# Segment sums accumulated in one PSUM bank with a single add per pair, and relation weights computed on the Vector engine alone

A Trainium2 kernel in raw Bass, reviewed for correctness before it was run.

## The reference

~~~python
import numpy as np
import jax
import jax.numpy as jnp
def _softmax(x, axis=-1):
    return jax.nn.softmax(x, axis=axis)
def _gelu(x):
    return jax.nn.gelu(x, approximate=True)
def _silu(x):
    return jax.nn.silu(x)
def _sigmoid(x):
    return jax.nn.sigmoid(x)
def _layernorm(x, axis=-1, eps=1e-05):
    m = jnp.mean(x, axis=axis, keepdims=True)
    v = jnp.var(x, axis=axis, keepdims=True)
    return (x - m) / jnp.sqrt(v + eps)
def _scatter_add(tgt, idx, src, axis=0):
    return tgt.at[idx].add(src)
def _segment_sum(src, seg, n):
    return jax.ops.segment_sum(src, seg, n)
kernel_name = 'mk_gnn_resnorm_d4_gnn_r8_b7263a'
def setup_inputs(seed: int=0):
    np.random.seed(seed)
    _w = jnp.asarray
    def _rec_inputs():
        import jax
        import jax.numpy as jnp
        _gk = jax.random.key(seed)
        x = -0.000202 + 1 * jax.random.normal(jax.random.fold_in(_gk, 1), (6250, 128), jnp.float32)
        src = jax.random.randint(jax.random.fold_in(_gk, 2), (200000,), 0, 6250, jnp.int32)
        dst = jnp.minimum((6250 * jax.random.uniform(jax.random.fold_in(_gk, 3), (200000,)) ** 2.0).astype(jnp.int32), 49999)
        _o = jnp.argsort(dst, stable=True)
        src = src[_o]
        dst = dst[_o]
        edge_attr_64 = jax.random.uniform(jax.random.fold_in(_gk, 12), (200000, 64), jnp.float32, 0.0, 1)
        edge_type_40 = jax.random.randint(jax.random.fold_in(_gk, 14), (200000,), 0, 40, jnp.int32)
        edge_weight = jax.random.uniform(jax.random.fold_in(_gk, 15), (200000,), jnp.float32, 0.0, 0.999998)
        return (x, src, dst, edge_attr_64, edge_type_40, edge_weight)
    x, src, dst, edge_attr_64, edge_type_40, edge_weight = _rec_inputs()
    def _L0_gnn_setup():
        import jax, jax.numpy as jnp
        import numpy as np
        N_NODES = 6250
        N_EDGES = 200000
        IN_FEAT = 128
        OUT_FEAT = 128
        NUM_RELS = 40
        key = jax.random.key(seed)
        ks = jax.random.split(key, 8)
        h = jax.random.normal(ks[0], (N_NODES, IN_FEAT), dtype=jnp.float32)
        W = jax.random.normal(ks[1], (OUT_FEAT, IN_FEAT), dtype=jnp.float32) / np.sqrt(IN_FEAT)
        attn_w = jax.random.normal(ks[2], (1, 2 * OUT_FEAT), dtype=jnp.float32) / np.sqrt(2 * OUT_FEAT)
        rel_emb = jax.random.normal(ks[3], (NUM_RELS, 1), dtype=jnp.float32)
        rel_emb = rel_emb.at[0].set(0.0)
        stdv = 1.0 / np.sqrt(OUT_FEAT)
        bias_w = jax.random.uniform(ks[4], (OUT_FEAT,), minval=-stdv, maxval=stdv, dtype=jnp.float32)
        src = jax.random.randint(ks[5], (N_EDGES,), 0, N_NODES, dtype=jnp.int32)
        dst = jax.random.randint(ks[6], (N_EDGES,), 0, N_NODES, dtype=jnp.int32)
        etype = jax.random.randint(ks[7], (N_EDGES,), 0, NUM_RELS, dtype=jnp.int32)
        return {'h': h, 'W': W, 'attn_w': attn_w, 'rel_emb': rel_emb, 'bias_w': bias_w, 'src': src, 'dst': dst, 'etype': etype}
    _L0_gnn_all = _L0_gnn_setup()
    _L0_gnn_in = {k: v for k, v in _L0_gnn_all.items() if k in ('W', 'attn_w', 'rel_emb', 'bias_w')}
    del _L0_gnn_all
    def _L1_gnn_setup():
        import jax, jax.numpy as jnp
        import numpy as np
        N_NODES = 6250
        N_EDGES = 100000
        DIM_IN = 128
        DIM_OUT = 128
        key = jax.random.key(seed)
        k1, k2, k3, k4 = jax.random.split(key, 4)
        node_feature = jax.random.normal(k1, (N_NODES, DIM_IN), dtype=jnp.float32)
        edge_index = jax.random.randint(k2, (2, N_EDGES), 0, N_NODES, dtype=jnp.int64)
        W_l = jax.random.normal(k3, (DIM_OUT, DIM_IN), dtype=jnp.float32) * (1.0 / np.sqrt(DIM_IN))
        W_r = jax.random.normal(k4, (DIM_OUT, DIM_IN), dtype=jnp.float32) * (1.0 / np.sqrt(DIM_IN))
        return {'node_feature': node_feature, 'edge_index': edge_index, 'W_l': W_l, 'W_r': W_r}
    _L1_gnn_all = _L1_gnn_setup()
    _L1_gnn_in = {k: v for k, v in _L1_gnn_all.items() if k in ('W_l', 'W_r')}
    del _L1_gnn_all
    def _L2_gnn_setup():
        import jax, jax.numpy as jnp
        import numpy as np
        N_NODES = 12500
        N_EDGES = 80000
        D_IN = 128
        HIDDEN = 128
        OUT = 128
        def _graph_conv(x, src, dst, w, W_rel, b_rel, W_root, n_nodes):
            msg = x[src] * w[:, None]
            agg = jax.ops.segment_sum(msg, dst, num_segments=n_nodes)
            return agg @ W_rel.T + b_rel + x @ W_root.T
        key = jax.random.key(seed)
        ks = jax.random.split(key, 16)
        x = jax.random.normal(ks[0], (N_NODES, D_IN), dtype=jnp.float32)
        edge_index = jax.random.randint(ks[1], (2, N_EDGES), 0, N_NODES, dtype=jnp.int64)
        edge_weight = jax.random.uniform(ks[2], (N_EDGES,), dtype=jnp.float32)
        def lin(k, fan_in, fan_out):
            s = 1.0 / np.sqrt(fan_in)
            return jax.random.uniform(k, (fan_out, fan_in), minval=-s, maxval=s, dtype=jnp.float32)
        params = {'W_rel1': lin(ks[3], D_IN, HIDDEN), 'b_rel1': jnp.zeros((HIDDEN,), jnp.float32), 'W_root1': lin(ks[4], D_IN, HIDDEN), 'W_rel2': lin(ks[5], HIDDEN, HIDDEN), 'b_rel2': jnp.zeros((HIDDEN,), jnp.float32), 'W_root2': lin(ks[6], HIDDEN, HIDDEN), 'W_rel3': lin(ks[7], HIDDEN, OUT), 'b_rel3': jnp.zeros((OUT,), jnp.float32), 'W_root3': lin(ks[8], HIDDEN, OUT)}
        return {'x': x, 'edge_index': edge_index, 'edge_weight': edge_weight, **params}
    _L2_gnn_all = _L2_gnn_setup()
    _L2_gnn_in = {k: v for k, v in _L2_gnn_all.items() if k in ('W_rel1', 'b_rel1', 'W_root1', 'W_rel2', 'b_rel2', 'W_root2', 'W_rel3', 'b_rel3', 'W_root3')}
    del _L2_gnn_all
    def _L3_gnn_setup():
        import jax, jax.numpy as jnp
        import numpy as np
        N_NODES = 5000
        N_EDGES = 80000
        IN_CH = 128
        OUT_CH = 128
        NUM_RBF = 64
        key = jax.random.key(seed)
        ks = jax.random.split(key, 8)
        x = jax.random.normal(ks[0], (N_NODES, IN_CH), dtype=jnp.float32)
        edge_index = jax.random.randint(ks[1], (2, N_EDGES), 0, N_NODES, dtype=jnp.int64)
        edge_rbf = jax.random.uniform(ks[2], (N_EDGES, NUM_RBF), dtype=jnp.float32)
        s1 = 1.0 / np.sqrt(NUM_RBF)
        s2 = 1.0 / np.sqrt(OUT_CH)
        sl = 1.0 / np.sqrt(IN_CH)
        W1 = jax.random.normal(ks[3], (NUM_RBF, OUT_CH), dtype=jnp.float32) * s1
        b1 = jnp.zeros((OUT_CH,), dtype=jnp.float32)
        W2 = jax.random.normal(ks[4], (OUT_CH, OUT_CH), dtype=jnp.float32) * s2
        b2 = jnp.zeros((OUT_CH,), dtype=jnp.float32)
        Wl = jax.random.normal(ks[5], (IN_CH, OUT_CH), dtype=jnp.float32) * sl
        bl = jnp.zeros((OUT_CH,), dtype=jnp.float32)
        return {'x': x, 'edge_index': edge_index, 'edge_rbf': edge_rbf, 'W1': W1, 'b1': b1, 'W2': W2, 'b2': b2, 'Wl': Wl, 'bl': bl}
    _L3_gnn_all = _L3_gnn_setup()
    _L3_gnn_in = {k: v for k, v in _L3_gnn_all.items() if k in ('W1', 'b1', 'W2', 'b2', 'Wl', 'bl')}
    del _L3_gnn_all
    return {'x': x, 'src': src, 'dst': dst, 'edge_attr_64': edge_attr_64, 'edge_type_40': edge_type_40, 'edge_weight': edge_weight, 'L0_gnn_W': _L0_gnn_in['W'], 'L0_gnn_attn_w': _L0_gnn_in['attn_w'], 'L0_gnn_rel_emb': _L0_gnn_in['rel_emb'], 'L0_gnn_bias_w': _L0_gnn_in['bias_w'], 'L1_gnn_W_l': _L1_gnn_in['W_l'], 'L1_gnn_W_r': _L1_gnn_in['W_r'], 'L2_gnn_W_rel1': _L2_gnn_in['W_rel1'], 'L2_gnn_b_rel1': _L2_gnn_in['b_rel1'], 'L2_gnn_W_root1': _L2_gnn_in['W_root1'], 'L2_gnn_W_rel2': _L2_gnn_in['W_rel2'], 'L2_gnn_b_rel2': _L2_gnn_in['b_rel2'], 'L2_gnn_W_root2': _L2_gnn_in['W_root2'], 'L2_gnn_W_rel3': _L2_gnn_in['W_rel3'], 'L2_gnn_b_rel3': _L2_gnn_in['b_rel3'], 'L2_gnn_W_root3': _L2_gnn_in['W_root3'], 'L3_gnn_W1': _L3_gnn_in['W1'], 'L3_gnn_b1': _L3_gnn_in['b1'], 'L3_gnn_W2': _L3_gnn_in['W2'], 'L3_gnn_b2': _L3_gnn_in['b2'], 'L3_gnn_Wl': _L3_gnn_in['Wl'], 'L3_gnn_bl': _L3_gnn_in['bl']}
def reference(x, src, dst, edge_attr_64, edge_type_40, edge_weight, L0_gnn_W, L0_gnn_attn_w, L0_gnn_rel_emb, L0_gnn_bias_w, L1_gnn_W_l, L1_gnn_W_r, L2_gnn_W_rel1, L2_gnn_b_rel1, L2_gnn_W_root1, L2_gnn_W_rel2, L2_gnn_b_rel2, L2_gnn_W_root2, L2_gnn_W_rel3, L2_gnn_b_rel3, L2_gnn_W_root3, L3_gnn_W1, L3_gnn_b1, L3_gnn_W2, L3_gnn_b2, L3_gnn_Wl, L3_gnn_bl):
    import jax
    import jax.numpy as jnp
    def _L0_gnn_ref(h, W, attn_w, rel_emb, bias_w, src, dst, etype):
        import jax, jax.numpy as jnp
        import numpy as np
        N_NODES = 6250
        N_EDGES = 200000
        IN_FEAT = 128
        OUT_FEAT = 128
        NUM_RELS = 40
        n = h.shape[0]
        out_feat = W.shape[0]
        z = h @ W.T
        w1 = attn_w[0, :out_feat]
        w2 = attn_w[0, out_feat:]
        s_src = z @ w1
        s_dst = z @ w2
        e = jax.nn.leaky_relu(s_src[src] + s_dst[dst], negative_slope=0.01)
        rel_alpha = rel_emb[etype, 0]
        m = jax.ops.segment_max(e, dst, num_segments=n)
        num = jnp.exp(e - m[dst])
        den = jax.ops.segment_sum(num, dst, num_segments=n)
        alpha = num / den[dst]
        w_e = (rel_alpha * alpha)[:, None]
        h_agg = jax.ops.segment_sum(w_e * z[src], dst, num_segments=n)
        return h_agg + bias_w
    def _L1_gnn_ref(node_feature, edge_index, W_l, W_r):
        import jax, jax.numpy as jnp
        import numpy as np
        N_NODES = 6250
        N_EDGES = 100000
        DIM_IN = 128
        DIM_OUT = 128
        n = node_feature.shape[0]
        src = edge_index[0]
        dst = edge_index[1]
        msgs = node_feature[src]
        summed = jax.ops.segment_sum(msgs, dst, num_segments=n)
        deg = jax.ops.segment_sum(jnp.ones((msgs.shape[0],), dtype=node_feature.dtype), dst, num_segments=n)
        aggr = summed / jnp.maximum(deg, 1.0)[:, None]
        return aggr @ W_l.T + node_feature @ W_r.T
    def _L2_gnn_ref(x, edge_index, edge_weight, W_rel1, b_rel1, W_root1, W_rel2, b_rel2, W_root2, W_rel3, b_rel3, W_root3):
        import jax, jax.numpy as jnp
        import numpy as np
        N_NODES = 12500
        N_EDGES = 80000
        D_IN = 128
        HIDDEN = 128
        OUT = 128
        def _graph_conv(x, src, dst, w, W_rel, b_rel, W_root, n_nodes):
            msg = x[src] * w[:, None]
            agg = jax.ops.segment_sum(msg, dst, num_segments=n_nodes)
            return agg @ W_rel.T + b_rel + x @ W_root.T
        src, dst = (edge_index[0], edge_index[1])
        n = x.shape[0]
        h = jax.nn.relu(_graph_conv(x, src, dst, edge_weight, W_rel1, b_rel1, W_root1, n))
        h = jax.nn.relu(_graph_conv(h, src, dst, edge_weight, W_rel2, b_rel2, W_root2, n))
        h = _graph_conv(h, src, dst, edge_weight, W_rel3, b_rel3, W_root3, n)
        return h
    def _L3_gnn_ref(x, edge_index, edge_rbf, W1, b1, W2, b2, Wl, bl):
        import jax, jax.numpy as jnp
        import numpy as np
        N_NODES = 5000
        N_EDGES = 80000
        IN_CH = 128
        OUT_CH = 128
        NUM_RBF = 64
        weight = jnp.maximum(edge_rbf @ W1 + b1, 0.0) @ W2 + b2
        h = x @ Wl + bl
        row, col = (edge_index[0], edge_index[1])
        msg = h[col] * weight
        out = jax.ops.segment_sum(msg, row, num_segments=x.shape[0])
        return out
    edge_index = jnp.stack([src, dst])
    x = _layernorm(x + _L0_gnn_ref(x, L0_gnn_W, L0_gnn_attn_w, L0_gnn_rel_emb, L0_gnn_bias_w, src, dst, edge_type_40), axis=-1)
    x = _layernorm(x + _L1_gnn_ref(x, edge_index, L1_gnn_W_l, L1_gnn_W_r), axis=-1)
    x = _layernorm(x + _L2_gnn_ref(x, edge_index, edge_weight, L2_gnn_W_rel1, L2_gnn_b_rel1, L2_gnn_W_root1, L2_gnn_W_rel2, L2_gnn_b_rel2, L2_gnn_W_root2, L2_gnn_W_rel3, L2_gnn_b_rel3, L2_gnn_W_root3), axis=-1)
    x = _layernorm(x + _L3_gnn_ref(x, edge_index, edge_attr_64, L3_gnn_W1, L3_gnn_b1, L3_gnn_W2, L3_gnn_b2, L3_gnn_Wl, L3_gnn_bl), axis=-1)
    return x
_drawn_inputs = setup_inputs
def setup_inputs(seed=0):
    import zlib
    import numpy as np
    out = dict(_drawn_inputs(seed))
    spreads = {'L2_gnn_b_rel1': (0.0, 0.1),
     'L2_gnn_b_rel2': (0.0, 0.1),
     'L2_gnn_b_rel3': (0.0, 0.1),
     'L3_gnn_b1': (0.0, 0.1),
     'L3_gnn_b2': (0.0, 0.1),
     'L3_gnn_bl': (0.0, 0.1)}
    factors = {}
    for name, (base, spread) in spreads.items():
        noise = np.random.default_rng([zlib.crc32(name.encode()), seed]).standard_normal(out[name].shape)
        drawn = base * np.exp(spread * noise) if base else spread * noise
        out[name] = jnp.asarray(drawn.astype(out[name].dtype))
    for name, factor in factors.items():
        out[name] = (out[name] * factor).astype(out[name].dtype)
    return out
~~~

## The kernel before

This version passed the check below.

Parts that the change does not touch are left out, as marked.

~~~python
from contextlib import ExitStack
import concourse.bass as bass
import concourse.mybir as mybir
from concourse.alu_op_type import AluOpType as ALU
P = 128
F = 128
N_NODES = 6250
N_EDGES = 200000
N_RELS = 40
N_RBF = 64
NB = -(-N_NODES // P)
NP_ = NB * P
TILES = 8
GE = TILES * P
NG = -(-N_EDGES // GE)
EP = NG * GE
SLOTS = 4
TURNS = NG // SLOTS
PAD_NODE = NP_ - 1
assert NG % SLOTS == 0 and TURNS == NB and PAD_NODE >= N_NODES
HG = NG // 2
ZW = F + 4
S_SRC, S_DST, S_PARTS = F, F + 1, 2 * (F + 2)
PARTS = 4
MW = F + 1
HUGE = 3.0e38
TINY = 1.0e-30
EPS = 1.0e-5
SLOPE = 0.01
C_IDENT, C_TRI, C_ONES, C_NODE, C_GROUP = 0, P, 2 * P, 3 * P, 3 * P + NB
C_SPREAD = C_GROUP + 2
C_WIDTH = C_SPREAD + GE
FAR = 2.0 ** 51
# ... lines 34 to 37 left out
AX = mybir.AxisListType.X
ACT = mybir.ActivationFunctionType
def build_program(nc, T, out):
    ctx = ExitStack()
    with ctx:
        def sb(name, shape, dt=f32):
            return ctx.enter_context(nc.sbuf_tensor(name, shape, dt))
        live = []
        def sem(name):
            live.append(nc.alloc_semaphore(name=name))
            return live[-1]
        def release_semaphores():
            with nc.Block() as block:
                @block.gpsimd
                def _(e):
                    nc.clear_and_free_semaphores(list(live))
                    e.drain()
            live.clear()
        def dram(name, shape, dt=f32):
            return nc.dram_tensor(name, shape, dt, kind="Internal").ap()
# ... lines 58 to 69 left out
        W = {n: sb("w_" + n, [P, F + 2 if n == "L0_gnn_Wt" else F]) for n in names}
        attn = sb("attn", [P, 2])
        bias_names = ["L0_gnn_bias_w", "L2_gnn_b_rel1", "L2_gnn_b_rel2", "L2_gnn_b_rel3", "L3_gnn_b2", "L3_gnn_bl"]
        bias = {n: sb("b_" + n, [P, F]) for n in bias_names}
        b1_col = sb("b1_col", [P, 1])
        rel_row = sb("rel_row", [P, N_RELS])
        src_i = sb("src_i", [P, NG * TILES], i32)
        dst_weight = sb("dst_weight", [P, 2 * NG * TILES])
        dst_f, weight = dst_weight[:, 0:NG * TILES], dst_weight[:, NG * TILES:2 * NG * TILES]
        type_f = sb("type_f", [P, NG * TILES])
        pos = type_f
        pos_i = sb("pos_i", [P, NG * TILES], i32)
        X = sb("X", [P, NB * F])
        A = sb("A", [P, NB * ZW])
        H = sb("H", [P, NB * F])
        src_block, mask, cum, rel = (H[:, k * NG * TILES:(k + 1) * NG * TILES] for k in range(4))
        rows = sb("rows", [P, SLOTS, TILES, ZW])
        idx = sb("idx", [P, SLOTS, TILES], i32)
        onehot = sb("onehot", [P, TILES, P])
        onehot_t = sb("onehot_t", [P, GE])
        dst_bc = sb("dst_bc", [P, 2, GE], i32)
        table_dst = sb("table_dst", [1, 2 * NG], i32)
        table_src = sb("table_src", [1, 2 * NG], i32)
        small = sb("small", [P, 64])
        tot = sb("tot", [P, NB])
        base = sb("base", [P, NB])
        start_of = sb("start_of", [P, NB])
        end_of = sb("end_of", [P, NB])
        stats = sb("stats", [P, NB, 6])
        mv = sb("mv", [P, NB, 2])
        rstd = sb("rstd", [P, NB])
        tT = sb("tT", [P, 2, 2 * P])
        one_f = sb("one_f", [P, 1])
        one_col = sb("one_col", [P, 1], bf16)
        wide, wide2, wide4 = (ctx.enter_context(nc.psum_tensor(n, [P, GE], f32)) for n in ("wide", "wide2", "wide4"))
        bank = [w[:, h * 512:(h + 1) * 512] for w in (wide, wide2, wide4) for h in range(2)]
        bank += [ctx.enter_context(nc.psum_tensor(f"bank{k}", [P, 512], f32)) for k in (6, 7)]
        def A_(w):
            return A[:, 0:NB * w].rearrange("p (b f) -> p b f", f=w)
        Xv = X[:, :].rearrange("p (b f) -> p b f", f=F)
        z_table = dram("z_table", (NP_, ZW))
        x_tables = [dram(f"x_table{k}", (NP_, F)) for k in range(4)]
        sorted_rows = dram("sorted_rows", (EP, MW))
        range_dst = dram("range_dst", (NG, 2), i32)
        range_src = dram("range_src", (NG, 2), i32)
        s_small, s_edge, s_iota, s_w = sem("s_small"), sem("s_edge"), sem("s_iota"), sem("s_w")
        s_gd, s_rng, s_rng_out, s_rng_in = sem("s_gd"), sem("s_rng"), sem("s_rng_out"), sem("s_rng_in")
        n_w = [0]
        gd = onehot[:, :, :].rearrange("p a b -> p (a b)").bitcast(i32)
        with nc.Block() as block:
            @block.sync
            def _(e):
                e.dma_start(consts[:, :], T["consts"][:, 0:C_SPREAD]).then_inc(s_small, 16)
                e.dma_start(onehot_t[0:PARTS * TILES, :], T["consts"][0:PARTS * TILES, C_SPREAD:C_WIDTH]
                            ).then_inc(s_small, 16)
                e.dma_start(src_i[:, :], T["src_c"]).then_inc(s_edge, 16)
                e.dma_start(dst_bc[:, 0, 0:GE], T["dst_row"][0:P, :]).then_inc(s_gd, 16)
                e.dma_start(dst_bc[0:NG - P, 1, 0:GE], T["dst_row"][P:NG, :]).then_inc(s_gd, 16)
                e.dma_start(X[:, :].rearrange("p (b f) -> p b f", f=F),
                            T["x"].rearrange("(b p) f -> p b f", p=P)).then_inc(s_edge, 16)
                e.dma_start(weight[:, :], T["weight_c"]).then_inc(s_edge, 16)
                e.dma_start(iota[:, :], T["iota"].to_broadcast([P, NP_])).then_inc(s_iota, 16)
                e.wait_ge(s_rng, 1)
                e.dma_start(range_dst[0:P, :], small[:, 4:6].bitcast(i32)).then_inc(s_rng_out, 16)
                e.dma_start(range_dst[P:NG, :], small[0:NG - P, 6:8].bitcast(i32)).then_inc(s_rng_out, 16)
                e.wait_ge(s_rng_out, 32)
                e.dma_start(table_dst[:, :], range_dst.rearrange("(a g) c -> a (g c)", a=1)).then_inc(s_rng_in, 16)
                e.wait_ge(s_rng_in, 16)
                e.wait_ge(s_iota, 16)
            @block.scalar
            def _(e):
                e.dma_start(dst_f[:, :].bitcast(i32), T["dst_c"]).then_inc(s_edge, 16)
                e.dma_start(type_f[:, :].bitcast(i32), T["type_c"]).then_inc(s_edge, 16)
                for n in names:
                    e.dma_start(W[n][:, 0:F], T[n]).then_inc(s_w, 16)
                    n_w[0] += 16
                e.dma_start(attn[:, :], T["attn"]).then_inc(s_w, 16)
                e.dma_start(b1_col[:, :], T["b1_col"]).then_inc(s_w, 16)
                e.dma_start(rel_row[:, :], T["rel_row"].to_broadcast([P, N_RELS])).then_inc(s_w, 16)
                n_w[0] += 48
                for n in bias_names:
# ... lines 151 to 154 left out
            def _(e):
# ... lines 156 to 165 left out
                for c, rows_ in ((0, P), (1, NG - P)):
                    e.tensor_scalar(small[0:rows_, 2 * c + 1:2 * c + 2], small[0:rows_, 2 * c + 1:2 * c + 2],
                                    float(P), None, ALU.add)
                e.drain()
                for c, rows_ in ((0, P), (1, NG - P)):
                    e.tensor_copy(small[0:rows_, 8 + 2 * c:10 + 2 * c].bitcast(i32), small[0:rows_, 2 * c:2 * c + 2])
                e.drain()
                for c, rows_ in ((0, P), (1, NG - P)):
                    ins = e.tensor_scalar(small[0:rows_, 4 + 2 * c:6 + 2 * c].bitcast(i32),
                                          small[0:rows_, 8 + 2 * c:10 + 2 * c].bitcast(i32), 7, None,
                                          ALU.arith_shift_right)
                ins.then_inc(s_rng, 1)
                e.wait_ge(s_edge, 80)
                e.tensor_copy(dst_f[:, :], dst_f[:, :].bitcast(i32))
                e.tensor_copy(type_f[:, :], type_f[:, :].bitcast(i32))
                e.tensor_scalar(pos_i[:, :], src_i[:, :], 7, None, ALU.arith_shift_right)
                e.drain()
                e.tensor_copy(src_block[:, :], pos_i[:, :])
                e.drain()
        def node_products(tag, parts, w_out, finish, store=None):
            s_t, s_tc, s_o, s_f = sem(tag + "_t"), sem(tag + "_tc"), sem(tag + "_o"), sem(tag + "_f")
            k = len(parts)
            def run(block):
                @block.tensor
                def _(e):
                    def transposes(b):
                        if b >= 2:
                            e.wait_ge(s_tc, b - 1)
                        for n, (get, _) in enumerate(parts):
                            ins = e.matmul(wide[:, 512 * (b % 2) + n * P:512 * (b % 2) + (n + 1) * P], lhsT=get(b), rhs=ident,
                                           start=True, stop=True)
                        ins.then_inc(s_t, 1)
                    transposes(0)
                    for b in range(NB):
# ... lines 200 to 204 left out
                        for n, (_, w) in enumerate(parts):
                            ins = e.matmul(bank[2 + b % 2][:, 0:w_out], lhsT=tT[:, b % 2, n * P:(n + 1) * P],
                                           rhs=w[:, 0:w_out], start=(n == 0), stop=(n == k - 1))
                        ins.then_inc(s_o, 1)
                @block.scalar
                def _(e):
# ... lines 211 to 216 left out
                def _(e):
                    for b in range(NB):
                        e.wait_ge(s_o, b + 1)
                        finish(e, b, bank[2 + b % 2])
                        e.drain().then_inc(s_f, 1)
                    if store:
                        store(e)
            return run
        def layernorm(tag, to):
            s_v, s_sd, s_y, s_st = sem(tag + "_v"), sem(tag + "_sd"), sem(tag + "_y"), sem(tag + "_st")
            with nc.Block() as block:
                @block.vector
                def _(e):
# ... lines 230 to 234 left out
                    e.drain()
                    e.tensor_scalar(rstd[:, :], mv[:, :, 1], EPS, None, ALU.add).then_inc(s_v, 1)
                    e.wait_ge(s_sd, 1)
                    e.reciprocal(rstd[:, :], rstd[:, :])
                    e.drain()
                    for b in range(NB):
                        e.tensor_scalar(Xv[:, b, :], Xv[:, b, :], mv[:, b, 0:1], rstd[:, b:b + 1],
                                        ALU.subtract, ALU.mult)
                    e.drain().then_inc(s_y, 1)
                @block.scalar
                def _(e):
                    e.wait_ge(s_v, 1)
                    e.activation(rstd[:, :], rstd[:, :], ACT.Sqrt).then_inc(s_sd, 1)
                @block.sync
                def _(e):
                    e.wait_ge(s_y, 1)
                    if to is not None:
                        store_nodes(e, to, Xv, s_st)
        def store_nodes(e, to, view, s_st):
            if to is out:
                full = N_NODES // P
                e.dma_start(out[0:full * P, :].rearrange("(b p) f -> p b f", p=P), view[:, 0:full, :]).then_inc(s_st, 16)
                e.dma_start(out[full * P:N_NODES, :], view[0:N_NODES - full * P, full, :]).then_inc(s_st, 16)
                e.wait_ge(s_st, 32)
            else:
                e.dma_start(to.rearrange("(b p) f -> p b f", p=P), view).then_inc(s_st, 16)
                e.wait_ge(s_st, 16)
        def range_registers(e, tag):
            return e.alloc_register(tag + "_first"), e.alloc_register(tag + "_end")
        def load_range(e, table, g, regs):
            e.load(list(regs), table[0:1, bass.ds(2 * g, 2)])
        def block_range(e, table, g, regs):
            load_range(e, table, g, regs)
            return same_range(e, regs)
        def same_range(e, regs):
            return (e.snap(regs[0], min_val=0, max_val=NB - 1), e.snap(regs[1], min_val=1, max_val=NB))
        def mark(e, s):
            e.matmul(bank[7][0:1, 0:1], lhsT=one_col[:, 0:1], rhs=one_col[:, 0:1], start=True, stop=True).then_inc(s, 1)
        def pe_sums(e, lo, hi, half_ready, half_done, group_rows, width, c):
            with e.Fori(lo, hi):
                e.reg_add(c, c, 1)
                for h in range(2):
                    e.wait_ge(half_ready[h], c)
                    for t in range(4 * h, 4 * h + 4):
                        ins = e.matmul(bank[2 + h][:, 0:width], lhsT=onehot[:, t, :], rhs=group_rows[:, t, 0:width],
                                       start=(t == 4 * h), stop=(t == 4 * h + 3))
                    ins.then_inc(half_done[h], 1)
        def half_onehot(e, h, b, ids):
            return e.tensor_tensor(onehot[:, 4 * h:4 * h + 4, :],
                                   iota[:, bass.ds(b * P, P)].unsqueeze(1).to_broadcast([P, 4, P]),
                                   ids.to_broadcast([P, 4, P]), ALU.is_equal)
        def add_half(e, h, b, width, scaled):
            to, new = A[:, bass.ds(b * width, width)], bank[2 + h][:, 0:width]
            if scaled and h == 0:
                e.scalar_tensor_tensor(out=to, in0=to, scalar=scale_now[:, 0:1], in1=new, op0=ALU.mult, op1=ALU.add)
            else:
                e.tensor_tensor(to, to, new, ALU.add)
        def dve_sums_begin(e, tag, half_done, width):
            e.memset(A[:, 0:NB * width], 0.0)
            for h in range(2):
                e.memset(bank[2 + h][:, :], 0.0)
            e.drain()
            for h in range(2):
                e.sem_inc(half_done[h], 1)
            last_b = e.alloc_register(tag + "_last_b")
            e.reg_mov(last_b, 0)
            return counter(e, tag + "_dve_pairs"), last_b
        def dve_sums(e, lo, hi, half_ready, half_done, ids_of, c, last_b, width, scale=None):
            with e.Fori(lo, hi) as b:
                e.reg_add(c, c, 1)
                before = e.snap(last_b)
                for h in range(2):
                    e.wait_ge(half_done[h], c)
                    e.sem_inc(note["dve"], 1)
                    add_half(e, h, before, width, scale is not None)
                    e.drain()
                    half_onehot(e, h, b, ids_of(h)).then_inc(half_ready[h], 1)
                    if h == 0 and scale is not None:
                        e.tensor_copy(scale_now[:, :], scale[:, bass.ds(b, 1)])
                e.reg_mov(last_b, b)
        def dve_sums_end(e, half_done, c, last_b, width, scaled=False):
            before = e.snap(last_b)
            e.reg_add(c, c, 1)
            for h in range(2):
                e.wait_ge(half_done[h], c)
                e.sem_inc(note["dve"], 1)
                add_half(e, h, before, width, scaled)
                e.drain()
        def counter(e, name, first=0):
            c = e.alloc_register(name)
            e.reg_mov(c, first)
            return c
        def gathers(tag, table, width, s_free):
            s_idx = sem(tag + "_idx")
            s_rows = [sem(f"{tag}_rows{s}") for s in range(SLOTS)]
            def run(block):
                @block.gpsimd
                def _(e):
                    with e.Fori(0, TURNS) as i:
                        for s in range(SLOTS):
                            e.wait_ge(s_free[s], i + 1)
                            e.tensor_copy(idx[:, s, :], src_i[:, bass.ds(i * (SLOTS * TILES) + s * TILES, TILES)]
                                          ).then_inc(s_idx, 1)
                            e.wait_ge(s_idx, i * SLOTS + (s + 1))
                            e.sem_inc(note["pool"], 1)
                            for t in range(TILES):
                                e.indirect_dma_start(
                                    out=rows[:, s, t, 0:width], out_offset=None, in_=table,
                                    in_offset=bass.IndirectOffsetOnAxis(ap=idx[:, s, t:t + 1], axis=0),
                                ).then_inc(s_rows[s], 16)
            return run, s_rows
        def load_dst_bc(e, s_free_, s_in):
            with e.Fori(0, TURNS) as i:
                for s in range(SLOTS):
                    k = s % 2
                    e.wait_ge(s_free_[k], i * 2 + (s // 2 + 1))
                    e.dma_start(dst_bc[:, k, :], T["dst_row"][bass.ds(i * SLOTS + s, 1), :].to_broadcast([P, GE])
                                ).then_inc(s_in[k], 16)
        note = {n: nc.alloc_semaphore(name="note_" + n) for n in ("dve", "pe", "act", "pool")}
        s_wa, s_wc, s_zst = sem("l0_wa"), sem("l0_wc"), sem("l0_zst")
        W0 = W["L0_gnn_Wt"]
        with nc.Block() as block:
            @block.tensor
            def _(e):
                e.matmul(bank[7][:, 0:2], lhsT=W["L0_gnn_W"][:, :], rhs=attn[:, :], start=True, stop=True
                         ).then_inc(s_wa, 1)
            @block.vector
            def _(e):
                e.wait_ge(s_wa, 1)
                e.tensor_copy(W0[:, F:F + 2], bank[7][:, 0:2]).then_inc(s_wc, 1)
                e.wait_ge(s_wc, 1)
        s_dst_n = sb("s_dst_n", [P, NB])
        far_node = sb("far_node", [P, NB])
        s_dst_p = sb("s_dst_p", [P, NB, PARTS], bf16)
        def finish_z(e, b, ps):
            e.tensor_copy(Z[:, b, 0:F + 2], ps[:, 0:F + 2])
            e.tensor_copy(s_dst_n[:, b:b + 1], ps[:, S_DST:S_DST + 1])
            if b < DVE_RELS:
                add_relation(e, b, mask, rel, b == 0)
        DVE_RELS = 21
        mask_pool, rel_pool = pos_i[:, :].bitcast(f32), cum
        def add_relation(e, r, marked, to, first):
            if first:
                e.tensor_scalar(to[:, :], type_f[:, :], float(r), rel_row[:, r:r + 1], ALU.is_equal, ALU.mult)
            else:
                e.tensor_scalar(marked[:, :], type_f[:, :], float(r), rel_row[:, r:r + 1], ALU.is_equal, ALU.mult)
                e.drain()
                e.tensor_tensor(to[:, :], to[:, :], marked[:, :], ALU.add)
            e.drain()
        Z = A_(ZW)
        Z_parts = A[:, 0:NB * ZW].bitcast(bf16).rearrange("p (b f) -> p b f", f=2 * ZW)[:, :, S_PARTS:S_PARTS + PARTS]
        assert DVE_RELS <= NB
        run = node_products("l0z", [(lambda b: Xv[:, b, :], W0)], F + 2, finish_z)
        with nc.Block() as block:
            run(block)
            @block.gpsimd
            def _(e):
                for r in range(DVE_RELS, N_RELS):
                    add_relation(e, r, mask_pool, rel_pool, r == DVE_RELS)
        s_parts = sem("l0_parts")
        rest = sb("rest", [P, NB])
        with nc.Block() as block:
            @block.vector
            def _(e):
                e.tensor_copy(Z_parts[:, :, 0], Z[:, :, S_SRC])
                e.memset(Z_parts[:, :, 3], 0.0)
                e.drain()
                e.tensor_tensor(rest[:, :], Z[:, :, S_SRC], Z_parts[:, :, 0], ALU.subtract)
                e.drain()
                e.tensor_copy(Z_parts[:, :, 1], rest[:, :])
                e.drain()
                e.tensor_tensor(rest[:, :], rest[:, :], Z_parts[:, :, 1], ALU.subtract)
                e.drain()
                e.tensor_copy(Z_parts[:, :, 2], rest[:, :])
                e.drain().then_inc(s_parts, 1)
                e.tensor_tensor(rel[:, :], rel[:, :], rel_pool[:, :], ALU.add)
                e.tensor_copy(s_dst_p[:, :, 0], s_dst_n[:, :])
                e.tensor_scalar(far_node[:, :], node_id, -FAR, None, ALU.mult)
                e.drain()
                e.tensor_tensor(rest[:, :], s_dst_n[:, :], s_dst_p[:, :, 0], ALU.subtract)
                e.drain()
                e.tensor_copy(s_dst_p[:, :, 1], rest[:, :])
                e.drain()
                e.tensor_tensor(s_dst_p[:, :, 2], rest[:, :], s_dst_p[:, :, 1], ALU.subtract)
                e.drain()
            @block.sync
            def _(e):
                e.wait_ge(s_parts, 1)
                store_nodes(e, z_table, Z, s_zst)
        away = sb("away", [P, GE])
        onehot_th = onehot_t[:, 0:GE // 2].bitcast(bf16)
        hid = sb("hid", [P, GE])
        s_max = sb("s_max", [P, NB])
        m_node = sb("m_node", [P, NB])
        m_step = sb("m_step", [P, 2, NB])
        m_scale = sb("m_scale", [P, 2, NB])
        scale_now = sb("scale_now", [P, 1])
        q = sb("q", [P, 6], bf16)
        m_now = sb("m_now", [P, 3])
        look_sum = sb("look_sum", [P, TILES * 6])
        look_all = sb("look_all", [P, TILES, 2])
        e_edge = sb("e_edge", [P, TILES])
        num = sb("num", [P, TILES])
        row_scale = sb("row_scale", [P, TILES])
        s_src_p = sb("s_src_p", [P, PARTS * TILES], bf16)
        s_src_t = sb("s_src_t", [PARTS * TILES, P], bf16)
        rows_h = rows[:, :, :, :].rearrange("p s t w -> p (s t w)").bitcast(bf16).rearrange(
            "p (s t w) -> p s t w", s=SLOTS, t=TILES)
        s_free = [sem(f"l0_free{s}") for s in range(SLOTS)]
        run_gather, s_rows = gathers("l0g", z_table, ZW, s_free)
        s_bc = [sem(f"l0_bc{k}") for k in range(2)]
        s_bcf = [sem(f"l0_bcf{k}") for k in range(2)]
        s_ot, s_away, s_away_free, s_picked, s_turned, s_brought, s_sbc, s_q, s_look, s_ee, s_num, s_w_, s_scaled = (
            sem("l0_" + n) for n in ("ot", "away", "away_free", "picked", "turned", "brought", "sbc", "q", "look", "ee", "num", "w", "scaled"))
        half_ready, half_done = ([sem(f"l0_{n}{h}") for h in range(2)] for n in ("ready_half", "done_half"))
        look = bank[4][:, 0:6 * TILES]
        with nc.Block() as block:
            run_gather(block)
# ... lines 453 to 456 left out
            def _(e):
                def bring(g, i, s):
                    e.wait_ge(s_rows[s], (i + 1) * 16 * TILES)
                    e.sem_inc(note["act"], 1)
                    e.copy(s_src_p[:, :].rearrange("p (t k) -> p t k", k=PARTS),
                           rows_h[:, s, :, S_PARTS:S_PARTS + PARTS]).then_inc(s_picked, 1)
                    e.wait_ge(s_turned, g + 1)
                    e.sem_inc(note["act"], 1)
                    e.copy(s_src_t[:, :], bank[5][0:PARTS * TILES, 0:P]).then_inc(s_brought, 1)
                def scale_rows(g, s):
                    e.wait_ge(s_w_, g + 1)
                    e.sem_inc(note["act"], 1)
                    for t in range(TILES):
                        ins = e.activation(rows[:, s, t, 0:F], rows[:, s, t, 0:F], ACT.Copy,
                                           scale=row_scale[:, t:t + 1])
                    ins.then_inc(s_scaled, 1)
                c = counter(e, "l0_act_pairs", 1)
                regs = range_registers(e, "l0_act")
                before = e.alloc_register("l0_act_before")
                for k in range(2):
                    e.sem_inc(s_bcf[k], 1)
                e.reg_mov(before, 0)
                for first in (s_away, s_ot, s_q, s_look, s_away_free, s_away_free):
                    e.sem_inc(first, 1)
                bring(0, 0, 0)
                with e.Fori(0, TURNS) as i:
                    for s in range(SLOTS):
                        g, k = i * SLOTS + s, s % 2
                        lo, hi = block_range(e, table_dst, g, regs)
                        e.wait_ge(s_bc[k], (i * 2 + (s // 2 + 1)) * 16)
                        e.sem_inc(note["act"], 1)
                        with e.Fori(lo, hi) as b:
                            e.wait_ge(s_ot, c)
                            e.wait_ge(s_look, c)
                            e.reg_add(c, c, 1)
                            e.wait_ge(s_away_free, c)
                            e.sem_inc(note["act"], 1)
                            e.activation(away[:, :], dst_bc[:, k, :], ACT.Square, scale=FAR,
                                         bias=far_node[:, bass.ds(b, 1)]).then_inc(s_away, 1)
                            e.wait_ge(s_away, c)
                            e.sem_inc(note["act"], 1)
                            ins = e.activation(onehot_th, away[:, :], ACT.Relu, scale=-1.0, bias=one_f[:, 0:1])
                            ins.then_inc(s_ot, 1)
                        e.drain().then_inc(s_bcf[k], 1)
                        if s:
                            scale_rows(g - 1, s - 1)
                        else:
                            with e.If(i > 0):
                                scale_rows(e.snap(before, min_val=0, max_val=NG - 1), SLOTS - 1)
                        if s < SLOTS - 1:
                            bring(g + 1, i, s + 1)
                        else:
                            with e.If(i < TURNS - 1):
                                bring(g + 1, i + 1, 0)
                        e.wait_ge(s_ee, g + 1)
                        e.sem_inc(note["act"], 1)
                        e.activation(num[:, :], e_edge[:, :], ACT.Exp)
                        e.activation(m_scale[:, k, :], m_step[:, k, :], ACT.Exp).then_inc(s_num, 1)
                    e.reg_mov(before, i * SLOTS + (SLOTS - 1))
                scale_rows(NG - 1, SLOTS - 1)
            @block.tensor
            def _(e):
                c = counter(e, "l0_pe_looks", 1)
                c2 = counter(e, "l0_pe_pairs")
                regs = [range_registers(e, f"l0_pe{s}") for s in range(SLOTS)]
                ranges = [None] * SLOTS
                e.reg_mov(regs[-1][0], 0)
                e.reg_mov(regs[-1][1], 1)
                before = e.alloc_register("l0_pe2_before")
                e.reg_mov(before, 0)
                def spread_s(g):
                    e.wait_ge(s_picked, g + 1)
                    e.sem_inc(note["pe"], 1)
                    e.matmul(bank[5][0:PARTS * TILES, 0:P], lhsT=s_src_p[:, :],
                             rhs=ident_h[:, :], start=True, stop=True).then_inc(s_turned, 1)
                    e.wait_ge(s_brought, g + 1)
                    e.sem_inc(note["pe"], 1)
                    for t in range(TILES):
                        ins = e.matmul(wide[:, t * P:(t + 1) * P],
                                       lhsT=spread[:, t * P:(t + 1) * P], rhs=s_src_t[:, :], start=True, stop=True)
                    ins.then_inc(s_sbc, 1)
                def sums(g, s, lo, hi):
                    e.wait_ge(s_scaled, g + 1)
                    e.sem_inc(note["pe"], 1)
                    pe_sums(e, lo, hi, half_ready, half_done, rows[:, s, :, :], MW, c2)
                    mark(e, s_free[s])
                for s in range(SLOTS):
                    e.sem_inc(s_free[s], 1)
                spread_s(0)
                with e.Fori(0, TURNS) as i:
                    for s in range(SLOTS):
                        g = i * SLOTS + s
                        ranges[s] = lo, hi = block_range(e, table_dst, g, regs[s])
                        with e.Fori(lo, hi):
                            e.reg_add(c, c, 1)
                            e.wait_ge(s_ot, c)
                            e.wait_ge(s_q, c)
                            e.sem_inc(note["pe"], 1)
                            for t in range(TILES):
                                ins = e.matmul(look[:, 6 * t:6 * t + 6], lhsT=onehot_th[:, t * P:(t + 1) * P],
                                               rhs=q[:, :], start=True, stop=True)
                            ins.then_inc(s_look, 1)
                        if s < SLOTS - 1:
                            spread_s(g + 1)
                        else:
                            with e.If(i < TURNS - 1):
                                spread_s(g + 1)
                        if s:
                            sums(g - 1, s - 1, *ranges[s - 1])
                        else:
                            with e.If(i > 0):
                                sums(e.snap(before, min_val=0, max_val=NG - 1), SLOTS - 1, *same_range(e, regs[-1]))
# ... lines 569 to 669 left out
        def sum_pass(tag, table, weighted, extra):
# ... lines 671 to 675 left out
            with nc.Block() as block:
                run_gather(block)
                if weighted:
                    @block.scalar
                    def _(e):
                        with e.Fori(0, TURNS) as i:
                            for s in range(SLOTS):
                                e.wait_ge(s_rows[s], (i + 1) * 16 * TILES)
                                e.sem_inc(note["act"], 1)
                                for t in range(TILES):
                                    ins = e.activation(
                                        rows[:, s, t, 0:F], rows[:, s, t, 0:F], ACT.Copy,
                                        scale=weight[:, bass.ds(i * (SLOTS * TILES) + (s * TILES + t), 1)])
                                ins.then_inc(s_ready[s], 1)
                @block.tensor
                def _(e):
# ... lines 692 to 732 left out
        with nc.Block() as block:
            @block.tensor
            def _(e):
                e.matmul(bank[4][:, 0:NB], lhsT=tri, rhs=tot[:, :], start=True, stop=True)
                e.matmul(bank[5][:, 0:NB], lhsT=ones, rhs=tot[:, :], start=True, stop=True).then_inc(s_ps, 1)
            @block.vector
            def _(e):
# ... lines 740 to 817 left out
        SPLIT = 7
# ... lines 819 to 833 left out
        with nc.Block() as block:
            run(block)
            @block.gpsimd
            def _(e):
                e.tensor_scalar(pos[:, :], pos[:, :], -1.0, None, ALU.add).then_inc(s_pos, 1)
                e.wait_ge(s_pos, 1)
                e.tensor_copy(pos_i[:, :], pos[:, :]).then_inc(s_pos, 1)
                e.wait_ge(s_pos, 2)
        b2_rows = sb("b2_rows", [P, 4 * F], bf16)
# ... lines 843 to 873 left out
        with nc.Block() as block:
# ... lines 875 to 886 left out
            def _(e):
                c = counter(e, "l3_pe_looks", 1)
                regs = range_registers(e, "l3_pe")
                def hidden(i, s):
# ... lines 891 to 893 left out
                    for h in range(2):
                        r = slice(h * N_RBF, (h + 1) * N_RBF)
                        ins = e.matmul(wide[:, h * 512:(h + 1) * 512], lhsT=W["L3_gnn_W1d"][r, 0:F], rhs=attr[r, k, :],
                                       start=True, stop=True)
                    ins.then_inc(s_mm1, 1)
                    mark(e, s_atf[k])
                def lookup(b, first):
                    e.reg_add(c, c, 1)
                    e.wait_ge(s_ot, c)
                    e.sem_inc(s_nt, 1)
                    for t in range(TILES):
                        for k, part in enumerate(h_parts):
                            ins = e.matmul(h_dst[:, t * P:(t + 1) * P], lhsT=onehot_th[:, t * P:(t + 1) * P],
                                           rhs=part[:, bass.ds(b * F, F)], start=(first and k == 0 and t % 4 == 0), stop=False)
                    ins.then_inc(s_look, 1)
                for k in range(2):
                    e.sem_inc(s_atf[k], 1)
                hidden(0, 0)
                with e.Fori(0, TURNS) as i:
                    for s in range(SLOTS):
# ... lines 914 to 929 left out
                        for t in range(TILES):
                            ins = e.matmul(filters[:, t * P:(t + 1) * P], lhsT=hid[:, t * P:(t + 1) * P],
                                           rhs=W["L3_gnn_W2"][:, :], start=False, stop=(t % 4 == 3))
                        ins.then_inc(s_mm2, 1)
                        if s < SLOTS - 1:
                            hidden(i, s + 1)
# ... lines 936 to 945 left out
            def _(e):
# ... lines 947 to 956 left out
                def messages(i, s):
# ... lines 958 to 967 left out
                    e.tensor_tensor(rows[:, s, :, 0:F], filters[:, :].rearrange("p (t f) -> p t f", f=F),
                                    h_sb[:, :].rearrange("p (t f) -> p t f", f=F), ALU.mult).then_inc(s_read, 1)
                    e.tensor_copy(rows[:, s, :, F], src_i[:, bass.ds(g * TILES, TILES)]).then_inc(s_msg, 1)
                for k in range(2):
                    e.sem_inc(s_bcf[k], 1)
# ... lines 973 to 993 left out
            def _(e):
                with e.Fori(0, TURNS) as i:
                    for s in range(SLOTS):
# ... lines 997 to 1001 left out
                        for t in range(TILES):
                            e.indirect_dma_start(
                                out=sorted_rows, out_offset=bass.IndirectOffsetOnAxis(ap=idx[:, s, t:t + 1], axis=0),
                                in_=rows[:, s, t, 0:MW], in_offset=None).then_inc(s_scat[s], 16)
                for s in range(SLOTS):
                    e.wait_ge(s_scat[s], TURNS * 16 * TILES)
# ... lines 1008 to 1048 left out
def kernel(**inputs):
# ... lines 1050 to 1098 left out
    T = {n: nc.dram_tensor("in_" + n, v.shape, mybir.dt.from_np(v.dtype), kind="ExternalInput").ap()
         for n, v in feeds.items()}
    out = nc.dram_tensor("out_0", (N_NODES, F), f32, kind="ExternalOutput").ap()
# ... lines 1102 to 1105 left out
~~~

## The change

Each (group, node block) pair used to produce two partial sums in two PSUM banks, and the Vector engine added each to `A`. The new code accumulates all eight tiles of a pair in `sums_bank`, so one add per pair suffices, while the one-hot matrix is still built and consumed in halves so that the Vector engine and TensorE overlap. The online-softmax rescale is folded into that single add. The relation weights are now built entirely by the Vector engine, one relation per node block inside `finish_z`, which removes the GpSimd share and the final merge.

~~~diff
--- before.py
+++ after.py
@@ -103,8 +103,9 @@
         one_col = sb("one_col", [P, 1], bf16)
         wide, wide2, wide4 = (ctx.enter_context(nc.psum_tensor(n, [P, GE], f32)) for n in ("wide", "wide2", "wide4"))
         bank = [w[:, h * 512:(h + 1) * 512] for w in (wide, wide2, wide4) for h in range(2)]
         bank += [ctx.enter_context(nc.psum_tensor(f"bank{k}", [P, 512], f32)) for k in (6, 7)]
+        sums_bank = bank[2]
         def A_(w):
             return A[:, 0:NB * w].rearrange("p (b f) -> p b f", f=w)
         Xv = X[:, :].rearrange("p (b f) -> p b f", f=F)
         z_table = dram("z_table", (NP_, ZW))
@@ -275,25 +276,24 @@
                 e.reg_add(c, c, 1)
                 for h in range(2):
                     e.wait_ge(half_ready[h], c)
                     for t in range(4 * h, 4 * h + 4):
-                        ins = e.matmul(bank[2 + h][:, 0:width], lhsT=onehot[:, t, :], rhs=group_rows[:, t, 0:width],
-                                       start=(t == 4 * h), stop=(t == 4 * h + 3))
+                        ins = e.matmul(sums_bank[:, 0:width], lhsT=onehot[:, t, :], rhs=group_rows[:, t, 0:width],
+                                       start=(t == 0), stop=(t == TILES - 1))
                     ins.then_inc(half_done[h], 1)
         def half_onehot(e, h, b, ids):
             return e.tensor_tensor(onehot[:, 4 * h:4 * h + 4, :],
                                    iota[:, bass.ds(b * P, P)].unsqueeze(1).to_broadcast([P, 4, P]),
                                    ids.to_broadcast([P, 4, P]), ALU.is_equal)
-        def add_half(e, h, b, width, scaled):
-            to, new = A[:, bass.ds(b * width, width)], bank[2 + h][:, 0:width]
-            if scaled and h == 0:
-                e.scalar_tensor_tensor(out=to, in0=to, scalar=scale_now[:, 0:1], in1=new, op0=ALU.mult, op1=ALU.add)
-            else:
-                e.tensor_tensor(to, to, new, ALU.add)
+        def add_sums(e, b, width, scaled):
+            to, new = A[:, bass.ds(b * width, width)], sums_bank[:, 0:width]
+            if scaled:
+                return e.scalar_tensor_tensor(out=to, in0=to, scalar=scale_now[:, 0:1], in1=new,
+                                              op0=ALU.mult, op1=ALU.add)
+            return e.tensor_tensor(to, to, new, ALU.add)
         def dve_sums_begin(e, tag, half_done, width):
             e.memset(A[:, 0:NB * width], 0.0)
-            for h in range(2):
-                e.memset(bank[2 + h][:, :], 0.0)
+            e.memset(sums_bank[:, :], 0.0)
             e.drain()
             for h in range(2):
                 e.sem_inc(half_done[h], 1)
             last_b = e.alloc_register(tag + "_last_b")
@@ -302,25 +302,27 @@
         def dve_sums(e, lo, hi, half_ready, half_done, ids_of, c, last_b, width, scale=None):
             with e.Fori(lo, hi) as b:
                 e.reg_add(c, c, 1)
                 before = e.snap(last_b)
-                for h in range(2):
-                    e.wait_ge(half_done[h], c)
+                e.wait_ge(half_done[0], c)
+                e.sem_inc(note["dve"], 1)
+                half_onehot(e, 0, b, ids_of(0))
+                e.wait_ge(half_done[1], c)
+                e.sem_inc(note["dve"], 1)
+                add_sums(e, before, width, scale is not None).then_inc(half_ready[0], 1)
+                if scale is not None:
+                    e.wait_ge(half_ready[0], c)
                     e.sem_inc(note["dve"], 1)
-                    add_half(e, h, before, width, scale is not None)
-                    e.drain()
-                    half_onehot(e, h, b, ids_of(h)).then_inc(half_ready[h], 1)
-                    if h == 0 and scale is not None:
-                        e.tensor_copy(scale_now[:, :], scale[:, bass.ds(b, 1)])
+                    e.tensor_copy(scale_now[:, :], scale[:, bass.ds(b, 1)])
+                half_onehot(e, 1, b, ids_of(1)).then_inc(half_ready[1], 1)
                 e.reg_mov(last_b, b)
         def dve_sums_end(e, half_done, c, last_b, width, scaled=False):
             before = e.snap(last_b)
             e.reg_add(c, c, 1)
-            for h in range(2):
-                e.wait_ge(half_done[h], c)
-                e.sem_inc(note["dve"], 1)
-                add_half(e, h, before, width, scaled)
-                e.drain()
+            e.wait_ge(half_done[1], c)
+            e.sem_inc(note["dve"], 1)
+            add_sums(e, before, width, scaled)
+            e.drain()
         def counter(e, name, first=0):
             c = e.alloc_register(name)
             e.reg_mov(c, first)
             return c
@@ -368,30 +370,21 @@
         s_dst_p = sb("s_dst_p", [P, NB, PARTS], bf16)
         def finish_z(e, b, ps):
             e.tensor_copy(Z[:, b, 0:F + 2], ps[:, 0:F + 2])
             e.tensor_copy(s_dst_n[:, b:b + 1], ps[:, S_DST:S_DST + 1])
-            if b < DVE_RELS:
-                add_relation(e, b, mask, rel, b == 0)
-        DVE_RELS = 21
-        mask_pool, rel_pool = pos_i[:, :].bitcast(f32), cum
-        def add_relation(e, r, marked, to, first):
-            if first:
-                e.tensor_scalar(to[:, :], type_f[:, :], float(r), rel_row[:, r:r + 1], ALU.is_equal, ALU.mult)
-            else:
-                e.tensor_scalar(marked[:, :], type_f[:, :], float(r), rel_row[:, r:r + 1], ALU.is_equal, ALU.mult)
-                e.drain()
-                e.tensor_tensor(to[:, :], to[:, :], marked[:, :], ALU.add)
-            e.drain()
+            if b < N_RELS:
+                e.tensor_scalar(mask[:, :], type_f[:, :], float(b), rel_row[:, b:b + 1], ALU.is_equal, ALU.mult)
+                e.drain()
+                if b:
+                    e.tensor_tensor(rel[:, :], rel[:, :], mask[:, :], ALU.add)
+                else:
+                    e.tensor_copy(rel[:, :], mask[:, :])
         Z = A_(ZW)
         Z_parts = A[:, 0:NB * ZW].bitcast(bf16).rearrange("p (b f) -> p b f", f=2 * ZW)[:, :, S_PARTS:S_PARTS + PARTS]
-        assert DVE_RELS <= NB
+        assert N_RELS <= NB
         run = node_products("l0z", [(lambda b: Xv[:, b, :], W0)], F + 2, finish_z)
         with nc.Block() as block:
             run(block)
-            @block.gpsimd
-            def _(e):
-                for r in range(DVE_RELS, N_RELS):
-                    add_relation(e, r, mask_pool, rel_pool, r == DVE_RELS)
         s_parts = sem("l0_parts")
         rest = sb("rest", [P, NB])
         with nc.Block() as block:
             @block.vector
@@ -406,9 +399,8 @@
                 e.tensor_tensor(rest[:, :], rest[:, :], Z_parts[:, :, 1], ALU.subtract)
                 e.drain()
                 e.tensor_copy(Z_parts[:, :, 2], rest[:, :])
                 e.drain().then_inc(s_parts, 1)
-                e.tensor_tensor(rel[:, :], rel[:, :], rel_pool[:, :], ALU.add)
                 e.tensor_copy(s_dst_p[:, :, 0], s_dst_n[:, :])
                 e.tensor_scalar(far_node[:, :], node_id, -FAR, None, ALU.mult)
                 e.drain()
                 e.tensor_tensor(rest[:, :], s_dst_n[:, :], s_dst_p[:, :, 0], ALU.subtract)
~~~

## The check

The check is the build for the chip, then a run in the instruction-level simulator with its race detector on. The run must end, and the outputs must be finite and agree with the reference within bounds. The ways it can end:

A. it passes
B. a data race: two accesses to the same memory (SBUF, PSUM or DRAM) that nothing orders, a PSUM bank conflict among them
C. a semaphore race: a wait that different increments can meet, or an increment or clear that is not ordered with a wait and can change what the wait sees
D. deadlock or hang: instructions wait on each other for ever, whether the build finds the cycle, the simulator stops, or the run times out
E. NaN or inf turns up in an output or on the way
F. wrong values: finite, but they differ from the reference by more than the check allows
G. a read of memory that was never written or still holds another tile's data, or an access out of bounds
H. the build refuses the kernel: no space, an operand or instruction that the hardware rules do not allow, or a check of the builder such as low-precision accumulation
I. the chip stops the program with an error

## The review, before the run

**Handshake counts.** `dve_sums_begin` raises both `half_done` semaphores to 1. Both pair counters become 1 at the first `e.reg_add(c, c, 1)`.

- In pair c the Vector engine waits for `half_done[0] >= c`, meaning half 0 of pair c-1 has been consumed. It then waits for `half_done[1] >= c`, meaning all of pair c-1 is done.
- It raises `half_ready[0]` to c on the add and `half_ready[1]` to c on the second one-hot.
- TensorE waits for exactly those values and raises each `half_done` to c+1.
- There are about 196 + 48 = 244 pairs at most, with one increment per side per pair. `dve_sums_end` waits for N+1 on `half_done[1]`, the value left by N pairs.

**Deadlock.** `half_ready[0]` of pair c now needs TensorE to have finished pair c-1 completely. TensorE runs pairs in order, and the old h=1 step already imposed that wait before the Vector engine could leave pair c. No new cycle appears.

**`sums_bank`.** TensorE writes it and the Vector engine reads it.
- The start matmul (`start=(t == 0)`) waits for `half_ready[0]`, which sits on the add that reads the previous sum.
- The add waits for `half_done[1]`, raised by the t=7 matmul.
- TensorE may pause between t=3 and t=4 with the group open, but nothing else uses that bank then. `look`, the turned scores, `wide` and `mark` use other banks.
- The Trainium skill's PSUM page says a first matmul clears the written bits of its whole bank. Only one group is open in this bank, so no partial sum is lost.
- The first add reads the memset zeros.

**`onehot` halves.** Half 0 is rewritten only after `half_done[0]`, while TensorE may still read tiles 4–7, which are disjoint. Half 1 is rewritten after `half_done[1]`.

The half-0 one-hot carries no increment of its own. `add_sums(...).then_inc(half_ready[0], 1)`, the next instruction on the same engine, covers it. The passing version relies on the same completion order: two `tensor_scalar` writes share one `ins.then_inc(s_rng, 1)`, and two DMAs then read them, one each.

**`A` across pairs.** Consecutive pairs can hit the same block, and the drain after the add is gone. The add raises `half_ready[0]`, TensorE waits on it, and its `half_done[1]` gates the next add. The read-after-write is closed through TensorE, and likewise for `dve_sums_end`.

**`scale_now`.** This deserves the least trust.
- Write after read: `e.wait_ge(half_ready[0], c)` on the Vector engine holds the copy until the add has finished reading. Only that add produces value c, so the wait is unambiguous.
- Read after write: the copy precedes `half_onehot(e, 1, ...)`. Its increment goes through TensorE to `half_done[1]` before the next add.
- Meaning: the add in pair c uses the factor stored in pair c-1 for `before`, as it did before. Formerly `A` was scaled and half 0 was added, then half 1 was added. Now `A*scale + (half0+half1)` is formed once, which is the same up to rounding.
- The m_scale read still precedes later Vector increments, so its reuse two groups later stays ordered.

**Semaphore ends.** The last `half_done[0]` increment is no longer waited on by the Vector engine. The last `s_free` marks are not waited on either, and the clear comes in a later block.

**Relations.** `N_RELS` = 40 ≤ `NB` = 49, so every relation is visited. `mask` is drained before the add, and `node_products` drains after `finish`, which orders `rel` and the reuse of `mask`. `b == 0` initialises `rel` by copy. `type_f` and `rel_row` were already read by this engine here.

`cum` and `pos_i` lose their scratch role. Later visible code writes `pos_i` from `pos`. The sorting use of `cum` is not shown, but it could hardly have depended on relation scratch.

**Shapes.** Width is at most 132 fp32 columns, which fits one bank. No partition offsets change. A hidden use of a removed name such as `add_half` or `mask_pool` would stop the build, but none is visible.

Chances: A 86%, B 5%, C 2%, D 2%, E 0.5%, F 2%, G 1%, H 1%, I 0.5%.
Forecast: A

## The result

The version passed the check.

## Which parts matter

Each of these was run through the same check:

- the change without its part at lines 279 to 280 (from `ins = e.matmul(bank[2 + h][:, 0:width], lhsT=onehot[:, t, :], rhs=grou`) of the kernel before: gave wrong values ("output 0 (6250, 128): relative error 2.279e-01 (under 2e-2 is asked for); farthest at (212, 83): -0.3450615704059601 for -2.727407217025757")

## Why

The numbers hold because TensorE and the Vector engine now agree on one bank. In `pe_sums` all eight tiles of a pair go to `sums_bank`. `start=(t == 0)` opens the accumulation once and `stop=(t == TILES - 1)` marks its last matmul. `add_sums` reads the same `sums_bank` once per pair.

The run with a part left out decides this point. There `pe_sums` still wrote `bank[2 + h]`, with a fresh start at t = 4, while `add_sums` read only `sums_bank`, which is `bank[2]`. The sums of tiles 4 to 7 landed in `bank[3]`, which no add read any more. The result was finite but wrong, with a relative error of 2.279e-01 where under 2e-2 is asked for. The check reported no race there; it was the comparison with the reference that exposed the fault.

A nearby slip would be the new bank with the old flag `start=(t == 4 * h)`. On the chip, the matmul at t = 4 would clear the written bits and overwrite tiles 0 to 3, losing the other half (not run).

**`sums_bank`.** The add waits at `e.wait_ge(half_done[1], c)`, which the t = 7 matmul of the previous pair raises. The matmul at t = 0 waits for `half_ready[0]`, which is on the add itself. Hanging that increment on the half-0 one-hot instead would let TensorE overwrite the sum while it was being read (not run).

**`onehot`.** Half 0 is rewritten after `half_done[0]`, when tiles 0 to 3 have been consumed, and tiles 4 to 7 are disjoint from it. Half 1 is rewritten after `half_done[1]`. The half-0 write has no increment of its own. The add that follows it on the same engine announces it, and the detector accepted that.

**`A`.** The drain after each add is gone from the loop. The next add waits for `half_done[1]`, TensorE raises that only after `half_ready[0]`, and the previous add raised `half_ready[0]`. The chain through TensorE therefore orders two adds to the same block. `dve_sums_end` waits on the same semaphore.

**`scale_now`.** The copy follows `e.wait_ge(half_ready[0], c)`, so the add has finished reading the old factor. It precedes `half_onehot(e, 1, b, ids_of(1)).then_inc(half_ready[1], 1)`, so the next add sees the new factor. The old block is scaled once and the whole sum is added. Copying before the add would apply the next factor to `before` (not run).

**Counts.** `dve_sums_begin` puts both `half_done` at 1. Pair c waits for c on each, raises each `half_ready` to c, and TensorE then raises each `half_done` to c + 1. After N pairs the end waits for N + 1 on `half_done[1]`, which is the value reached.

**Relations.** 40 relations fit in 49 node blocks. Block 0 initialises `rel` by a copy, and the drain in `node_products` after each `finish` orders both `rel` and the reuse of `mask`.

The evidence does not isolate the other parts. No run removes the wait on `half_ready[0]`, moves the increments or restores the GpSimd share, so their necessity is an argument from the code. Left-out code, such as the reuse of `m_scale` and the body of `sum_pass`, is covered only by the pass as a whole. Nothing shown says whether the change is faster.

## On a chip

The half-0 one-hot reaches TensorE through the increment of the next Vector instruction, the add. The Trainium skill's VectorE page says the pipeline flush between Vector instructions is not a data-visibility fence, and it measures stale reads within that engine but not this hand-over to TensorE. Whether the chip always has the one-hot in place by then is left open, and no chip run is shown.

## The review in hindsight

The forecast was right. The deciding step was the trace of `sums_bank`: the start matmul waits for the add that reads the old sum, the add waits for the t = 7 matmul, and only one accumulation is open in the bank. The count of N + 1 for `dve_sums_end` showed that the final wait is met.

The review also stated the arithmetic that the run with a part left out breaks: `A*scale + (half0+half1)` is formed once. That holds only if both halves reach the bank that `add_sums` reads. It named `scale_now` as the place of least trust, and the code orders the copy after the add's read with the wait on `half_ready[0]`; no run isolates that place.

Two steps were thinner than the rest. That the add's increment also covers the half-0 one-hot was supported by a precedent in the passing version, without weighing what the VectorE page says of visibility. "it could hardly have depended on relation scratch" is a likelihood about `cum`, not a closed check. Neither changed the outcome.

## What to carry to other kernels

When two partial sums are merged into one PSUM bank, check writer and reader together: the bank, the single start flag and the one add must change as a set. If the writer keeps the second bank while the add reads only the first, half the terms vanish; in the run above no race was reported, and the comparison with the reference showed it. A second start matmul on the same bank and partitions clears the written bits of the first and overwrites where it writes, so no matmul after the first of the merged group may carry the start flag.
